# A change to a kernel

A Trainium2 kernel in Tile for eight cores. Each change is traced through the code before it is run; then its result is given, and at the end why.

## The inputs

From the reference program:

~~~python
kernel_name = 'mk_decoder_postln_d1_seqx_r8_bc095a'
~~~

The reference program's inputs, by name, type and shape, before any split over the cores:

~~~text
x: bfloat16 [8, 128, 256]
ctx_512: bfloat16 [8, 128, 64]
L0_attn_in_proj_w: bfloat16 [1024, 256]
L0_attn_conv_w: bfloat16 [512, 4]
L0_attn_x_proj_w: bfloat16 [160, 512]
L0_attn_dt_proj_w: bfloat16 [512, 128]
L0_attn_dt_proj_b: bfloat16 [512]
L0_attn_A_log: bfloat16 [512, 16]
L0_attn_D: bfloat16 [512]
L0_attn_out_proj_w: bfloat16 [256, 512]
L0_xattn_Wq: bfloat16 [2048, 256]
L0_xattn_w_kc_q: bfloat16 [16, 128, 192]
L0_xattn_w_kc_kv: bfloat16 [16, 128, 64]
L0_xattn_W_qr: bfloat16 [16, 192, 64]
L0_xattn_W_kr: bfloat16 [16, 64, 64]
L0_xattn_Wo: bfloat16 [256, 2048]
L0_ffn_w_up: bfloat16 [512, 256]
L0_ffn_w_down: bfloat16 [256, 512]
~~~

## The kernel

This version passes the check below.

~~~python
import ml_dtypes
import numpy as np
import concourse.bass as bass
from concourse import mybir
F32 = mybir.dt.float32
BF = mybir.dt.bfloat16
AF = mybir.ActivationFunctionType
OP = mybir.AluOpType
AX = mybir.AxisListType
bf16 = ml_dtypes.bfloat16
ALL8 = ("core_a", "core_b", "hbm")
EPS = 1e-5
MAGIC = 12582912.0
def input_shard_spec():
    return {
        "x": (None, ALL8, None),
        "L0_xattn_Wq": (ALL8, None),
        "L0_xattn_w_kc_q": (ALL8, None, None),
        "L0_xattn_w_kc_kv": (ALL8, None, None),
        "L0_xattn_W_qr": (ALL8, None, None),
        "L0_xattn_W_kr": (ALL8, None, None),
        "L0_xattn_Wo": (None, ALL8),
    }
def _rope(length, dim):
    inv = 1.0 / 10000.0 ** (np.arange(0, dim, 2, dtype=np.float32) / dim)
    f = np.arange(length, dtype=np.float32)[:, None] * inv[None, :]
    return np.repeat(np.sin(f), 2, axis=-1), np.repeat(np.cos(f), 2, axis=-1)
def _consts():
    ident = np.eye(128, dtype=np.float32)
    h = np.array([[1.0]])
    while h.shape[0] < 512:
        h = np.block([[h, h], [h, -h]])
    had = h.reshape(4, 128, 512).transpose(1, 0, 2)
    selc = np.zeros((16, 16, 128), np.float32)
    for n in range(16):
        selc[n, n] = 1.0
    selm = np.zeros((128, 8, 128), np.float32)
    for g in range(2):
        for l in range(8):
            selm[64 * g + l, l] = 1.0
    s, c = _rope(128, 192)
    lo = np.concatenate([np.arange(96), np.arange(32)])
    mid = np.arange(32, 96)
    own = [lo, lo + 96, np.concatenate([mid, mid + 96])]
    swp = [lo + 96, lo, np.concatenate([mid + 96, mid])]
    sgn = [np.ones(128), -np.ones(128), np.concatenate([np.ones(64), -np.ones(64)])]
    tabq = np.zeros((8, 128, 2, 3, 8, 16), np.float32)
    for r in range(8):
        sb, cb = s[16 * r:16 * r + 16], c[16 * r:16 * r + 16]
        for k in range(3):
            tabq[r, :, 0, k] = cb[:, own[k]].T[:, None, :]
            tabq[r, :, 1, k] = (sgn[k][None, :] * sb[:, swp[k]]).T[:, None, :]
    s, c = _rope(128, 64)
    sk = s.copy()
    sk[:, :32] = -s[:, :32]
    tabk = np.stack([c, sk], axis=1)
    return (ident.astype(bf16), had.astype(bf16), selc.astype(bf16), selm.astype(bf16),
            tabq.reshape(8 * 128, 768).astype(bf16), tabk.astype(bf16))
def kernel(tc, ins, outs):
    nc = tc.nc
    V, S, G, T = nc.vector, nc.scalar, nc.gpsimd, nc.tensor
    out = outs[0]
    x, ctx = ins["x"], ins["ctx_512"]
    c_ident, c_had, c_selc, c_selm, c_tabq, c_tabk = _consts()
    d_ident = nc.inline_tensor(c_ident, name="c_ident")
    d_had = nc.inline_tensor(c_had, name="c_had")
    d_selc = nc.inline_tensor(c_selc, name="c_selc")
    d_selm = nc.inline_tensor(c_selm, name="c_selm")
    d_tabq = nc.inline_tensor(c_tabq, name="c_tabq")
    d_tabk = nc.inline_tensor(c_tabk, name="c_tabk")
    with tc.sbuf_pool(name="w", bufs=1) as W, tc.sbuf_pool(name="s3", bufs=3) as S3, \
            tc.psum_pool(name="pm", bufs=6) as PM, tc.psum_pool(name="py", bufs=1) as PY, \
            tc.psum_pool(name="pb", bufs=1) as PB:
        def sb(name, shape, dt=BF, tag=None):
            return W.tile(shape, dt, name=name, tag=tag or name)
        def bank(dt=F32):
            return PM.tile([128, 512 if dt == F32 else 1024], dt, name="bank", tag="bank")
        def bgbank(dt=F32):
            return PB.tile([128, 512 if dt == F32 else 1024], dt, name="bgbank", tag="bgbank")
        wz = sb("wz", [128, 512])
        V.memset(wz[:], 0.0)
        xt = sb("xt", [128, 256])
        nc.sync.dma_start(xt[:], x[:, :, :].rearrange("l b d -> (l b) d"))
        ident = sb("ident", [128, 128])
        nc.scalar.dma_start(ident[:], d_ident[:, :])
        win = sb("win", [128, 8, 256])
        win_src = ins["L0_attn_in_proj_w"][:, :].rearrange("(c p) d -> p c d", p=128)
        nc.sync.dma_start(win[:, 0:4, :], win_src[:, 0:4, :])
        convw = sb("convw", [128, 4, 4])
        nc.scalar.dma_start(convw[:], ins["L0_attn_conv_w"][:, :].rearrange("(c p) k -> p c k", p=128))
        alog = sb("alog", [128, 4, 16])
        nc.scalar.dma_start(alog[:], ins["L0_attn_A_log"][:, :].rearrange("(c p) n -> p c n", p=128))
        nc.sync.dma_start(win[:, 4:8, :], win_src[:, 4:8, :])
        wx = sb("wx", [128, 512])
        nc.sync.dma_start(wx[:], ins["L0_attn_x_proj_w"][0:128, :])
        wdt = sb("wdt", [128, 4, 128])
        nc.sync.dma_start(wdt[:], ins["L0_attn_dt_proj_w"][:, :].rearrange("(c p) r -> p c r", p=128))
        biasw = sb("biasw", [128, 512])
        V.memset(biasw[:], 0.0)
        wxb = sb("wxb", [128, 512])
        V.memset(wxb[:], 0.0)
        nc.sync.dma_start(wxb[0:32, :], ins["L0_attn_x_proj_w"][128:160, :])
        nc.sync.dma_start(biasw[0:1, :], ins["L0_attn_dt_proj_b"][:].unsqueeze(0))
        wqr = sb("wqr", [96, 2, 2, 64])
        for hf in range(2):
            nc.sync.dma_start(wqr[:, hf], ins["L0_xattn_W_qr"][:, 96 * hf:96 * hf + 96, :].rearrange("g q r -> q g r"))
        wkr = sb("wkr", [64, 2, 64])
        nc.sync.dma_start(wkr[:], ins["L0_xattn_W_kr"][:, :, :].rearrange("g d r -> d g r"))
        wo = sb("wo", [128, 2, 256])
        nc.sync.dma_start(wo[:], ins["L0_xattn_Wo"][:, :].rearrange("(t p) k -> p t k", p=128))
        wq = sb("wq", [128, 2, 256])
        nc.sync.dma_start(wq[:], ins["L0_xattn_Wq"][:, :].rearrange("(g k) d -> k g d", g=2))
        wkq = sb("wkq", [128, 2, 192])
        nc.sync.dma_start(wkq[:], ins["L0_xattn_w_kc_q"][:, :, :].rearrange("g k q -> k g q"))
        wkv = sb("wkv", [128, 2, 64])
        nc.sync.dma_start(wkv[:], ins["L0_xattn_w_kc_kv"][:, :, :].rearrange("g k q -> k g q"))
        dvec = sb("dvec", [128, 4])
        nc.sync.dma_start(dvec[:], ins["L0_attn_D"][:].rearrange("(c p) -> p c", p=128))
        selc = sb("selc", [16, 16, 128])
        nc.sync.dma_start(selc[:], d_selc[:, :, :])
        wout = sb("wout", [128, 2, 512])
        nc.sync.dma_start(wout[:], ins["L0_attn_out_proj_w"][:, :].rearrange("(t p) d -> p t d", p=128))
        ctxt = sb("ctxt", [128, 8, 64])
        nc.sync.dma_start(ctxt[:], ctx[:, :, :].rearrange("l k d -> k l d"))
        tabk = sb("tabk", [128, 2, 64])
        nc.sync.dma_start(tabk[:], d_tabk[:, :, :])
        wup = sb("wup", [128, 4, 256])
        nc.sync.dma_start(wup[:], ins["L0_ffn_w_up"][:, :].rearrange("(t p) d -> p t d", p=128))
        wdn = sb("wdn", [128, 2, 512])
        nc.sync.dma_start(wdn[:], ins["L0_ffn_w_down"][:, :].rearrange("(t p) d -> p t d", p=128))
        tabq = sb("tabq", [128, 2, 384])
        pid = nc.sync.partition_id()
        nc.sync.dma_start(tabq[:].rearrange("p a c -> p (a c)"), d_tabq[bass.ds(pid * 128, 128), :])
        selm = sb("selm", [128, 8, 128])
        nc.sync.dma_start(selm[:], d_selm[:, :, :])
        had = sb("had", [128, 4, 512])
        nc.sync.dma_start(had[:], d_had[:, :, :])
        def warm(n, w=512, front=False):
            ps = PY.tile([128, 512], F32, name="psY", tag="psY") if front else bgbank()
            for _ in range(n):
                T.matmul(ps[:, 0:w], wz[:, 0:128], wz[:, 0:w], start=True, stop=True)
        def warm_on(ps, n):
            for _ in range(n):
                T.matmul(ps[:], wz[:, 0:128], wz[:], start=False, stop=True, skip_group_check=True)
        def tpose(src, nblk, n=128, ps=None, o=0):
            ps = ps or bank(BF)
            for t in range(nblk):
                T.transpose(ps[:, o + t * n:o + t * n + n], src[:, t * 128:t * 128 + 128], ident[:])
            return ps
        def flat(t):
            return t.rearrange("p a b -> p (a b)")
        ET = mybir.EngineType
        order = tc.manual_schedule(engines={ET.PE, ET.DVE, ET.Activation, ET.Pool})
        order.__enter__()
        dum = sb("dum", [128, 1], F32)
        xpad = sb("xpad", [128, 4, 176])
        V.memset(xpad[:, :, 0:48], 0.0)
        xpal = sb("xpal", [128, 4, 176])
        V.memset(xpal[:, :, 0:48], 0.0)
        ones = sb("ones", [128, 128])
        V.memset(ones[:], 1.0)
        mhalf = sb("mhalf", [128, 1], F32)
        G.memset(mhalf[:], -0.5)
        onesf = sb("onesf", [128, 128], F32)
        G.memset(onesf[:], 1.0)
        magic = sb("magic", [128, 1], F32)
        G.memset(magic[:], MAGIC)
        qr0 = sb("qr0", [128, 2, 128])
        qr1 = sb("qr1", [128, 3, 64])
        krb = sb("krb", [128, 128])
        nident = sb("nident", [128, 128])
        G.tensor_scalar(nident[:], ident[:], -1.0, None, OP.mult)
        nm = [sb("nm%d" % hf, [128, 64]) for hf in range(2)]
        for t in (qr0, qr1, krb, nm[0], nm[1]):
            G.memset(t[:], 0.0)
        kv1 = sb("kv1", [128, 8, 80])
        G.memset(kv1[:, :, 64:80], 1.0)
        warm(7, front=True)
        aexp = sb("aexp", [128, 64], F32)
        xT = sb("xT", [128, 2, 128])
        winT = sb("winT", [128, 2, 2, 512])
        def win_transposed(half, t, e):
            ps = bank(BF)
            for c in range(4):
                T.transpose(ps[:, c * 128:c * 128 + 128], win[:, half * 4 + c, t * 128:t * 128 + 128], ident[:])
            if e is V:
                V.tensor_copy(winT[:, half, t], ps[:, 0:512])
            else:
                S.copy(winT[:, half, t], ps[:, 0:512])
        def in_proj(half, cs=range(4)):
            ps = bank()
            for c in cs:
                for t in range(2):
                    T.matmul(ps[:, (c - cs[0]) * 128:(c - cs[0]) * 128 + 128], winT[:, half, t, c * 128:c * 128 + 128], xT[:, t, :],
                             start=(t == 0), stop=(t == 1))
            return ps
        cdiag = sb("cdiag", [128, 4, 4, 128])
        def conv_diag(e, c):
            e.tensor_tensor(cdiag[:, c], ident[:].unsqueeze(1).to_broadcast([128, 4, 128]),
                            convw[:, c, :].unsqueeze(2).to_broadcast([128, 4, 128]), OP.mult)
        adiag = sb("adiag", [128, 4, 16, 128])
        aneg = sb("aneg", [128, 64])
        def a_diag(e, idx):
            for i in idx:
                e.tensor_scalar(adiag[:, i // 16, i % 16, :], ident[:], aexp[:, i:i + 1], -1.0, OP.mult, OP.mult)
        def a_diag_act(idx):
            for i in idx:
                S.activation(adiag[:, i // 16, i % 16, :], nident[:], AF.Copy, scale=aexp[:, i:i + 1])
        ps = tpose(xt, 2)
        V.tensor_copy(flat(xT[:]), ps[:, 0:256])
        for t in range(2):
            win_transposed(0, t, V if t == 0 else S)
        warm(2, front=True)
        S.activation(aexp[:], flat(alog[:]), AF.Exp)
        G.tensor_scalar(aneg[:], aexp[:], -1.0, None, OP.mult)
        conv_diag(G, 3)
        conv_diag(V, 0)
        conv_diag(V, 1)
        a_diag(G, range(1, 48, 2))
        psxs = [in_proj(0, (0, 1)), in_proj(0, (2, 3))]
        psxc = [bank(), bank()]
        def split_x(h):
            pxin = psxs[h][:, 0:256].rearrange("p (c t) -> p c t", c=2)
            S.copy(xpad[:, 2 * h:2 * h + 2, 48:176], pxin)
            V.tensor_tensor(xpal[:, 2 * h:2 * h + 2, 48:176], pxin, xpad[:, 2 * h:2 * h + 2, 48:176], OP.subtract)
        def conv(h, i, src):
            for c in range(2):
                for k in range(4):
                    T.matmul(psxc[h][:, c * 128:c * 128 + 128], cdiag[:, 2 * h + c, k, :],
                             src[:, 2 * h + c, k * 16:k * 16 + 128],
                             start=(k == 0 and i == 0 and c == 0), stop=(k == 3 and i == 1), skip_group_check=True)
        split_x(0)
        conv_diag(V, 2)
        split_x(1)
        S.activation(dum[:], mhalf[:], AF.Silu)
        conv(0, 0, xpad)
        conv(0, 1, xpal)
        win_transposed(1, 0, V)
        a_diag(V, range(0, 6, 2))
        conv(1, 0, xpad)
        conv(1, 1, xpal)
        wxT = sb("wxT", [128, 4, 160])
        u = sb("u", [128, 4, 128])
        uf = sb("uf", [128, 4, 128], F32)
        ul = sb("ul", [128, 4, 128])
        def silu_u(h):
            S.activation(flat(u[:, 2 * h:2 * h + 2]), psxc[h][:, 0:256], AF.Silu)
            S.activation(flat(uf[:, 2 * h:2 * h + 2]), psxc[h][:, 0:256], AF.Silu)
        def low_u(h):
            V.tensor_tensor(ul[:, 2 * h:2 * h + 2], uf[:, 2 * h:2 * h + 2], u[:, 2 * h:2 * h + 2], OP.subtract)
        silu_u(0)
        a_diag_act(range(40, 44, 2))
        win_transposed(1, 1, V)
        ps = bank(BF)
        for c in range(4):
            T.transpose(ps[:, c * 256:c * 256 + 128], wx[:, c * 128:c * 128 + 128], ident[:])
            T.transpose(ps[:, c * 256 + 128:c * 256 + 256], wxb[:, c * 128:c * 128 + 128], ident[:])
        low_u(0)
        V.tensor_copy(wxT[:], ps[:].rearrange("p (c k) -> p c k", c=4)[:, :, 0:160])
        silu_u(1)
        a_diag_act(range(44, 46, 2))
        psz = in_proj(1)
        low_u(1)
        wdtT = sb("wdtT", [128, 512])
        ps = tpose(flat(wdt[:]), 4)
        V.tensor_copy(wdtT[:], ps[:, 0:512])
        send = sb("send", [128, 1536])
        every = sb("every", [128, 8, 1536])
        foldT = sb("foldT", [128, 768])
        wk = wkq[:].rearrange("p g (h q) -> p g h q", h=2)
        def fold_q(t, ps):
            lq = wq[:, :, t * 128:t * 128 + 128]
            T.matmul(ps[:, 0:256].rearrange("p (h q) -> p h q", h=2)[:, :, 0:96], lq[:, 0], wk[:, 0],
                     start=True, stop=True, skip_group_check=True)
            T.matmul(ps[:, 0:256].rearrange("p (h q) -> p h q", h=2)[:, :, 96:128], lq[:, 1], wk[:, 1, :, 0:32],
                     start=False, stop=True, skip_group_check=True)
            T.matmul(ps[:, 256:384].rearrange("p (h q) -> p h q", h=2), lq[:, 1], wk[:, 1, :, 32:96],
                     start=False, stop=True, skip_group_check=True)
            return ps
        zs = sb("zs", [128, 4, 128])
        S.activation(flat(zs[:]), psz[:], AF.Silu)
        S.activation(dum[:], mhalf[:], AF.Softplus)
        a_diag(V, range(6, 12, 2))
        bcr = sb("bcr", [16, 256], F32)
        bcT = sb("bcT", [16, 128], F32)
        psr = bank()
        psdt = bank()
        psbc = bank()
        for c in range(4):
            T.matmul(psr[:, 0:128], wxT[:, c, 0:128], u[:, c, :], start=(c == 0), stop=False)
        for c in range(4):
            T.matmul(psdt[:, c * 128:c * 128 + 128], biasw[:, c * 128:c * 128 + 128], ones[:], start=(c == 0), stop=False,
                     skip_group_check=True)
        for c in range(4):
            T.matmul(psbc[:, 0:16], u[:, c, :], wxT[:, c, 128:144], start=(c == 0), stop=(c == 3))
        for c in range(4):
            T.matmul(psr[:, 0:128], wxT[:, c, 0:128], ul[:, c, :], start=False, stop=(c == 3))
        psft = bgbank(BF)
        for hf in range(2):
            T.transpose(psft[:, hf * 96:hf * 96 + 96], wqr[:, hf].rearrange("q g r -> q (g r)"), ident[0:96, 0:96])
        T.transpose(psft[:, 192:256], wkr[:].rearrange("d g r -> d (g r)"), ident[0:64, 0:64])
        for g in range(2):
            for t in range(2):
                T.transpose(psft[:, 256 + g * 256 + t * 128:256 + g * 256 + t * 128 + 128],
                            wo[:, t, g * 128:g * 128 + 128], ident[:])
        S.copy(foldT[:], psft[:, 0:768])
        dtr = sb("dtr", [128, 128])
        V.tensor_copy(dtr[:], psr[:, 0:128])
        dtl = sb("dtl", [128, 128])
        V.tensor_tensor(dtl[:], psr[:, 0:128], dtr[:], OP.subtract)
        delta = sb("delta", [128, 4, 128])
        for i, src in enumerate((dtr, dtl)):
            for c in range(4):
                T.matmul(psdt[:, c * 128:c * 128 + 128], wdtT[:, c * 128:c * 128 + 128], src[:], start=False, stop=(i == 1),
                         skip_group_check=True)
        for j in (1, 0):
            for i, src in enumerate((u, ul)):
                for c in range(4):
                    T.matmul(psbc[0:16, 128 + 128 * j:256 + 128 * j], wxT[:, c, 128 + 16 * j:144 + 16 * j], src[:, c, :],
                             start=(c == 0 and i == 0), stop=(c == 3 and i == 1))
        a_diag(V, range(12, 30, 2))
        cT = sb("cT", [16, 128])
        V.tensor_copy(cT[:], psbc[0:16, 256:384])
        btok = sb("btok", [128, 16])
        V.tensor_copy(btok[:], psbc[:, 0:16])
        bdiag = sb("bdiag", [128, 8, 16, 16])
        def b_diag(e, l):
            e.tensor_tensor(bdiag[:, l], btok[:].unsqueeze(2).to_broadcast([128, 16, 16]),
                            ident[:, l * 16:l * 16 + 16].unsqueeze(1).to_broadcast([128, 16, 16]), OP.mult)
        S.activation(flat(delta[:]), psdt[:], AF.Softplus)
        S.activation(dum[:], mhalf[:], AF.Exp)
        du = sb("du", [128, 4, 128])
        V.tensor_tensor(du[:], delta[:], u[:], OP.mult)
        cb = sb("cb", [128, 8, 16, 16])
        cps = {}
        def c_evac(q, e):
            dst = cb[:, :, q * 4:q * 4 + 4, :].rearrange("p l n b -> p n l b")
            src = cps[q][:].rearrange("p (n l b) -> p n l b", n=4, l=8)
            if e is S:
                S.copy(dst, src)
            else:
                V.tensor_copy(dst, src)
        def c_bcast(q, e, ps):
            for j in range(4):
                T.matmul(ps[:, j * 128:j * 128 + 128], selc[:, q * 4 + j, :], cT[:], start=(j == 0), stop=True,
                         skip_group_check=True)
            cps[q] = ps
            if e is not None:
                c_evac(q, e)
        LH = ((1, 4), (4, 8))
        dA = [[sb("dA%d%d" % (p, i), [128, b - a, 2, 16, 16]) for i, (a, b) in enumerate(LH)] for p in range(2)]
        def decay(i, k, ps=None):
            l0, l1 = LH[i]
            nt = 16 * (l1 - l0)
            p, c, q = k // 4, (k // 2) % 2, k % 2
            ps = ps or bank()
            for j in range(8):
                T.matmul(ps[:, j * nt:j * nt + nt], adiag[:, 2 * p + c, 8 * q + j, :],
                         delta[:, 2 * p + c, 16 * l0:16 * l1], start=True, stop=True)
            S.activation(dA[p][i][:, :, c, 8 * q:8 * q + 8, :].rearrange("p l n b -> p n l b"),
                         ps[:, 0:8 * nt].rearrange("p (n l b) -> p n l b", n=8, l=l1 - l0), AF.Exp)
        def decay_direct(i, k, e, tag):
            l0, l1 = LH[i]
            p, c, q = k // 4, (k // 2) % 2, k % 2
            nt = 16 * (l1 - l0)
            t = sb("ex%d%d" % (i, k), [128, 8, nt], F32, tag=tag)
            e.tensor_tensor(t[:], aneg[:, (2 * p + c) * 16 + 8 * q:(2 * p + c) * 16 + 8 * q + 8].unsqueeze(2).to_broadcast([128, 8, nt]),
                            delta[:, 2 * p + c, 16 * l0:16 * l1].unsqueeze(1).to_broadcast([128, 8, nt]), OP.mult)
            return t
        def decay_exp(i, k, t):
            l0, l1 = LH[i]
            p, c, q = k // 4, (k // 2) % 2, k % 2
            S.activation(dA[p][i][:, :, c, 8 * q:8 * q + 8, :].rearrange("p l n b -> p n l b"),
                         t[:].rearrange("p n (l b) -> p n l b", l=l1 - l0), AF.Exp)
        def pybank():
            return PY.tile([128, 512], F32, name="psY", tag="psY")
        YG = ((1, 3), (3, 5), (5, 7), (7, 8))
        pcs = [sb("pc%d" % i, [128, 4, 16, b - a, 16]) for i, (a, b) in enumerate(YG)]
        hps = [[None] * 8, [None] * 8]
        hsb = [[None] * 8, [None] * 8]
        prs = [[None] * 8, [None] * 8]
        duT = sb("duT", [128, 512])
        def dbu(p, l):
            ps = bank()
            for c in range(2):
                T.matmul(ps[:, c * 256:c * 256 + 256], duT[:, (2 * p + c) * 128:(2 * p + c) * 128 + 128],
                         bdiag[:, l].rearrange("p n b -> p (n b)"), start=(c == 0), stop=(l == 0 and c == 1),
                         skip_group_check=True)
            hps[p][l] = ps
        def carry(p, l):
            T.matmul(hps[p][l][:], ident[:], prs[p][l][:], start=False, stop=True, skip_group_check=True)
        def evac(p, l):
            h = S3.tile([128, 512], BF, name="h", tag="h%d" % p)
            S.copy(h[:], hps[p][l][:])
            hsb[p][l] = h
        def product(p, l):
            i = 0 if l < LH[0][1] else 1
            pr = S3.tile([128, 512], BF, name="pr", tag="pr%d" % p)
            src = hsb[p][l - 1] or hps[p][l - 1]
            V.tensor_tensor(pr[:], dA[p][i][:, l - LH[i][0]].rearrange("p c n b -> p (c n b)"), src[:], OP.mult)
            prs[p][l] = pr
        def ymul(p, l):
            yi = [k for k, (a, b) in enumerate(YG) if a <= l < b][0]
            for c in range(2):
                e = V if p == 0 or l >= 6 else G
                e.tensor_tensor(pcs[yi][:, 2 * p + c, :, l - YG[yi][0], :],
                                prs[p][l][:, c * 256:c * 256 + 256].rearrange("p (n b) -> p n b", n=16),
                                cb[:, l], OP.mult)
        def ysum(yi, ns):
            a, b = YG[yi]
            for n in ns:
                T.matmul(psY[:, :, a * 16:b * 16], ident[:], pcs[yi][:, :, n].rearrange("p c l b -> p c (l b)"),
                         start=(yi == 0 and n == 0), stop=(yi == 3 and n == 15), skip_group_check=True)
        ddiag = sb("ddiag", [128, 4, 128])
        dcb = sb("dcb", [128, 4, 128])
        woutT = sb("woutT", [128, 4, 256])
        wsum = sb("wsum", [128, 2], F32)
        wscr = sb("wscr", [128, 1024])
        kvc = sb("kvc", [128, 8, 64])
        kvs = sb("kvs", [128, 8, 64])
        def fold_m(ps):
            qr1f = flat(qr1[:])
            for k, lhs in enumerate((qr0[:, 0], qr0[:, 1], qr1f[:, 0:128], qr1f[:, 64:192])):
                T.matmul(ps[:, k * 128:k * 128 + 128], lhs, krb[:], start=True, stop=True)
            S.copy(send[:, 768:1280], ps[:])
        def fold_v(ps):
            for g in range(2):
                T.matmul(ps[64 * g:64 * g + 64, 0:256], wkv[:, g, :], foldT[:, g * 256 + 256:g * 256 + 512], start=True, stop=True)
            S.copy(send[:, 1280:1536], ps[:, 0:256])
        def fold_qs(t, ps):
            ps = fold_q(t, ps)
            S.copy(send[:, t * 384:t * 384 + 384], ps[:, 0:384])
        for k in range(2):
            decay(0, k)
        a_diag(V, (30,))
        b_diag(V, 0)
        warm(3, front=True)
        psd = tpose(flat(du[:]), 4)
        V.tensor_copy(duT[:], psd[:, 0:512])
        a_diag(V, (32, 34))
        V.tensor_copy(bcr[:], psbc[0:16, 128:384])
        a_diag(V, (36, 38, 46))
        ex6 = decay_direct(0, 6, V, "uf")
        b_diag(G, 1)
        b_diag(G, 2)
        decay(0, 2)
        psq0 = fold_q(0, pybank())
        decay(0, 3)
        warm_on(psq0, 1)
        psq1 = fold_q(1, bgbank())
        dbu(0, 0)
        decay(0, 4)
        decay(0, 5)
        product(0, 1)
        ex7 = decay_direct(0, 7, V, "wscr")
        dbu(1, 0)
        warm_on(psq1, 2)
        decay_exp(0, 6, ex6)
        S.copy(send[:, 0:384], psq0[:, 0:384])
        decay_exp(0, 7, ex7)
        S.copy(send[:, 384:768], psq1[:, 0:384])
        pq = foldT[:, 0:192].rearrange("p (h q) -> p h q", h=2)
        G.tensor_copy(qr0[0:64, :, 0:96], pq[0:64])
        G.tensor_copy(qr0[64:128, :, 96:128], pq[64:128, :, 0:32])
        G.tensor_copy(qr1[64:128, 0:2, :], pq[64:128, :, 32:96])
        G.tensor_copy(qr1[64:128, 2, :], pq[64:128, 0, 32:96])
        for g in range(2):
            G.tensor_copy(krb[64 * g:64 * g + 64, 64 * g:64 * g + 64], foldT[64 * g:64 * g + 64, 192:256])
        for l in range(3, 7):
            b_diag(G, l)
        G.tensor_tensor(bcT[:], bcr[:, 0:128], bcr[:, 128:256], OP.mult)
        fold_v(bank())
        dbu(0, 1)
        carry(0, 1)
        c_bcast(0, S, pybank())
        fold_m(bgbank())
        fold_gather = tc.collective(replica_groups=[list(range(8))], shared_outs=[every[:]], sems=1)
        cc = fold_gather.__enter__()
        (recv,) = cc.sems
        cc.remote_dma_broadcast_einops(every[:], send[:], remote_sem=recv, repeat="R p f -> S p R f")
        ex6 = decay_direct(1, 6, G, "uf")
        ex7 = decay_direct(1, 7, G, "wscr")
        product(1, 1)
        c_bcast(1, V, bank())
        dbu(1, 1)
        carry(1, 1)
        c_bcast(2, S, bank())
        product(0, 2)
        c_bcast(3, V, bank())
        decay(1, 0, pybank())
        dbu(0, 2)
        decay(1, 1, bgbank())
        carry(0, 2)
        dbu(1, 2)
        product(1, 2)
        carry(1, 2)
        ymul(0, 1)
        ymul(1, 1)
        decay_exp(1, 6, ex6)
        decay(1, 2)
        decay(1, 3, pybank())
        decay_exp(1, 7, ex7)
        dbu(0, 3)
        product(0, 3)
        carry(0, 3)
        decay(1, 4, bgbank())
        dbu(1, 3)
        product(1, 3)
        carry(1, 3)
        ymul(0, 2)
        ymul(1, 2)
        decay(1, 5, pybank())
        dbu(0, 4)
        dbu(1, 4)
        product(0, 4)
        carry(0, 4)
        psY = PY.tile([128, 4, 128], F32, name="psY", tag="psY")
        ysum(0, range(0, 8))
        ymul(0, 3)
        ymul(1, 3)
        product(1, 4)
        carry(1, 4)
        dbu(0, 5)
        dbu(1, 5)
        pscb = bgbank()
        T.matmul(pscb[:, 0:128], onesf[0:16, :], bcT[:], start=True, stop=True)
        product(0, 5)
        carry(0, 5)
        V.tensor_tensor(dcb[:], du[:], pscb[:, 0:128].unsqueeze(1).to_broadcast([128, 4, 128]), OP.mult)
        evac(0, 5)
        dbu(0, 6)
        ysum(0, range(8, 16))
        product(1, 5)
        carry(1, 5)
        dbu(1, 6)
        ymul(0, 4)
        ymul(1, 4)
        product(0, 6)
        carry(0, 6)
        evac(0, 6)
        product(1, 6)
        carry(1, 6)
        S.activation(wscr[:], flat(wup[:]), AF.Abs, accum_out=wsum[:, 0:1])
        ymul(0, 5)
        ymul(1, 5)
        ymul(0, 6)
        product(0, 7)
        ymul(1, 6)
        product(1, 7)
        for t in range(2):
            ps = bank(BF)
            for c in range(4):
                T.transpose(ps[:, c * 128:c * 128 + 128], wout[:, t, c * 128:c * 128 + 128], ident[:])
            S.copy(woutT[:, :, t * 128:t * 128 + 128], ps[:, 0:512].rearrange("p (c k) -> p c k", c=4))
        ysum(1, range(16))
        S.activation(wscr[:], flat(wdn[:]), AF.Abs, accum_out=wsum[:, 1:2])
        G.tensor_tensor(ddiag[:], ident[:].unsqueeze(1).to_broadcast([128, 4, 128]),
                        dvec[:].unsqueeze(2).to_broadcast([128, 4, 128]), OP.mult)
        ymul(0, 7)
        ymul(1, 7)
        G.tensor_tensor(kvc[:], ctxt[:], tabk[:, 0:1, :].to_broadcast([128, 8, 64]), OP.mult)
        G.tensor_tensor(kvs[:, :, 0:32], ctxt[:, :, 32:64], tabk[:, 1:2, 0:32].to_broadcast([128, 8, 32]), OP.mult)
        G.tensor_tensor(kvs[:, :, 32:64], ctxt[:, :, 0:32], tabk[:, 1:2, 32:64].to_broadcast([128, 8, 32]), OP.mult)
        G.tensor_tensor(kv1[:, :, 0:64], kvc[:], kvs[:], OP.add)
        cc.wait_inc(recv, 16, acquire=[every[:]])
        fold_gather.__exit__(None, None, None)
        ysum(2, range(16))
        for c in range(4):
            T.matmul(psY[:, c, :], ddiag[:, c, :], u[:, c, :], start=False, stop=False, skip_group_check=True)
        T.matmul(flat(psY[:]), ident[:], flat(dcb[:]), start=False, stop=False, skip_group_check=True)
        ysum(3, range(16))
        yg = sb("yg", [128, 4, 128])
        for k in range(2):
            V.tensor_tensor(yg[:, 2 * k:2 * k + 2], psY[:, 2 * k:2 * k + 2], zs[:, 2 * k:2 * k + 2], OP.mult)
        def layernorm(src, dst, name):
            st = sb(name + "st", [128, 6], F32)
            mv = sb(name + "mv", [128, 2], F32)
            V.bn_stats(st[:], src)
            V.bn_aggr(mv[:], st[:])
            ve = sb(name + "ve", [128, 1], F32)
            rstd = sb(name + "rs", [128, 1], F32)
            V.tensor_scalar(ve[:], mv[:, 1:2], EPS, None, OP.add)
            G.tensor_tensor(rstd[:], ve[:], mhalf[:], OP.pow)
            V.tensor_scalar(dst, src, mv[:, 0:1], rstd[:], OP.subtract, OP.mult)
        pso = bank()
        T.matmul(pso[:, 0:256], ident[:], xt[:], start=True, stop=False)
        for c in range(4):
            T.matmul(pso[:, 0:256], yg[:, c, :], woutT[:, c, :], start=False, stop=(c == 3))
        kvT = sb("kvT", [128, 8, 128])
        for lh in range(2):
            ps = bank(BF)
            for j in range(4):
                for g in range(2):
                    T.transpose(ps[64 * g:64 * g + 64, j * 128:j * 128 + 128], kv1[:, lh * 4 + j, 0:64], ident[:])
            S.copy(flat(kvT[:, lh * 4:lh * 4 + 4]), ps[:, 0:512])
        pss = bank()
        T.matmul(pss[:, 0:2], onesf[:], wsum[:], start=True, stop=True)
        warm(3)
        x1 = sb("x1", [128, 256])
        layernorm(pso[:, 0:256], x1[:], "l1")
        ps = tpose(x1, 2)
        x1T = sb("x1T", [128, 2, 128])
        V.tensor_copy(flat(x1T[:]), ps[:, 0:256])
        wsc = sb("wsc", [128, 2], F32)
        V.tensor_scalar(wsc[:], pss[:, 0:2], 1.0 / 131072.0, EPS, OP.mult, OP.max)
        thr = sb("thr", [128, 2], F32)
        nthr = sb("nthr", [128, 2], F32)
        V.tensor_scalar(thr[:], wsc[:], 0.5, None, OP.mult)
        V.tensor_scalar(nthr[:], wsc[:], -0.5, None, OP.mult)
        tern = []
        for i, w in enumerate((wup, wdn)):
            wf = flat(w[:])
            qa = sb("qa%d" % i, [128, 1024])
            qb = sb("qb%d" % i, [128, 1024], tag="qbt")
            G.tensor_scalar(qa[:], wf, thr[:, i:i + 1], None, OP.is_gt)
            G.tensor_scalar(qb[:], wf, nthr[:, i:i + 1], None, OP.is_lt)
            G.tensor_tensor(qa[:], qa[:], qb[:], OP.subtract)
            tern.append(qa)
        qkvT = sb("qkvT", [128, 8, 8, 16])
        qcs = [None] * 8
        psks = [None, None]
        def q_big(r):
            ps = bank()
            for k in range(3):
                for t in range(2):
                    T.matmul(ps[:, k * 128:k * 128 + 128], every[:, r, t * 384 + k * 128:t * 384 + k * 128 + 128],
                             x1T[:, t, :], start=(t == 0), stop=(t == 1))
            qb = S3.tile([128, 384], BF, name="qb")
            S.copy(qb[:], ps[:, 0:384])
            qc = S3.tile([128, 384], BF, name="qc")
            V.tensor_tensor(qc[:], qb[:], tabq[:, 0], OP.mult)
            qs = S3.tile([128, 384], BF, name="qs")
            V.tensor_tensor(qs[:], qb[:], tabq[:, 1], OP.mult)
            qcs[r] = (qc, qs)
        def q_key(r):
            half, hp = r // 4, r % 4
            if hp == 0:
                psks[half] = PY.tile([128, 512], F32, name="psY", tag="psY") if half == 0 else bgbank()
            qc, qs = qcs[r]
            terms = ((qc, 0, 0), (qc, 1, 1), (qc, 2, 2), (qs, 0, 1), (qs, 1, 0), (qs, 2, 3))
            for i, (src, k, m) in enumerate(terms):
                T.matmul(psks[half][:, hp * 128:hp * 128 + 128], every[:, r, 768 + m * 128:768 + m * 128 + 128],
                         src[:, k * 128:k * 128 + 128], start=(i == 0), stop=(i == 5))
            if hp == 3:
                S.copy(qkvT[:, :, half * 4:half * 4 + 4, :].rearrange("p l a b -> p a l b"),
                       psks[half][:].rearrange("p (a l b) -> p a l b", a=4, l=8))
        nmT = [sb("nmT%d" % hf, [64, 128]) for hf in range(2)]
        def row_scores(hf):
            pr2 = [bank(), bank()]
            for j in range(4):
                for lh in range(2):
                    l = lh * 4 + j
                    for g in range(2):
                        T.matmul(pr2[lh][64 * g:64 * g + 64, j * 128:j * 128 + 128],
                                 qkvT[64 * g:64 * g + 64, l, hf * 4:hf * 4 + 4, :].rearrange("p a b -> p (a b)"),
                                 kvT[64 * g:64 * g + 64, l, :], start=True, stop=True)
            return pr2
        def row_max(hf, lh, ps):
            V.tensor_reduce(nm[hf][:, lh * 4:lh * 4 + 4], ps[:].rearrange("p (l k) -> p l k", l=4),
                            AX.X, OP.max, negate=True)
        def max_t(hf, ps):
            T.transpose(ps[0:64, 0:128], nm[hf][:], ident[:])
            V.tensor_copy(nmT[hf][:], ps[0:64, 0:128])
        q_big(0)
        q_big(1)
        for r in range(8):
            if r + 2 < 8:
                q_big(r + 2)
            q_key(r)
            if r == 5:
                rows = row_scores(0)
                row_max(0, 0, rows[0])
            if r == 6:
                row_max(0, 1, rows[1])
        def key_scores(lh):
            pr2 = [bank(), bank()]
            for j in range(4):
                l = lh * 4 + j
                for g in range(2):
                    T.matmul(pr2[g][:, j * 128:j * 128 + 128], kvT[64 * g:64 * g + 64, l, :],
                             qkvT[64 * g:64 * g + 64, l].rearrange("p a b -> p (a b)"), start=(j == 0), stop=False,
                             skip_group_check=True)
            return pr2
        def less_max(lh, pr2):
            for j in range(4):
                l = lh * 4 + j
                for g in range(2):
                    for hf in range(2):
                        T.matmul(pr2[g][:, j * 128 + hf * 64:j * 128 + hf * 64 + 64], selm[0:64, l, :],
                                 nmT[hf][:, 64 * g:64 * g + 64], start=False, stop=True, skip_group_check=True)
            for g in range(2):
                S.activation(flat(pT[:, g, lh * 4:lh * 4 + 4, :]), pr2[g][:], AF.Exp)
        pT = sb("pT", [128, 2, 8, 128], tag="pc0")
        max_t(0, PY.tile([128, 1024], BF, name="psYb", tag="psY"))
        rows = row_scores(1)
        keys = [key_scores(0)]
        keys.append(key_scores(1))
        warm(2)
        row_max(1, 0, rows[0])
        row_max(1, 1, rows[1])
        max_t(1, PY.tile([128, 1024], BF, name="psYb", tag="psY"))
        warm(1)
        less_max(0, keys[0])
        less_max(1, keys[1])
        ctxr = sb("ctxr", [128, 8, 2, 64], tag="pc3")
        rsum = sb("rsum", [128, 4, 4], F32)
        ctxn = sb("ctxn", [128, 8, 8, 16], tag="pc2")
        pvs = []
        def ctx_norm(i):
            V.tensor_tensor(ctxr[:, (i // 2) * 4:(i // 2) * 4 + 4, i % 2, :], pvs[i][:, :, 0:64],
                            rsum[:, i, :].unsqueeze(2).to_broadcast([128, 4, 64]), OP.mult)
        def ctx_t(lh):
            ps = bgbank(BF) if lh else PY.tile([128, 1024], BF, name="psYb", tag="psY")
            for j in range(4):
                T.transpose(ps[:, j * 128:j * 128 + 128], ctxr[:, lh * 4 + j].rearrange("p g d -> p (g d)"), ident[:])
            dst = ctxn[:, :, lh * 4:lh * 4 + 4, :].rearrange("p a l b -> p l a b")
            src = ps[:, 0:512].rearrange("p (l a b) -> p l a b", l=4, a=8)
            if lh:
                V.tensor_copy(dst, src)
            else:
                S.copy(dst, src)
        for i in range(4):
            ps = bank()
            pv = ps[:, 0:260].rearrange("p (l k) -> p l k", l=4)
            for j in range(4):
                l = (i // 2) * 4 + j
                T.matmul(pv[:, j, :], pT[:, i % 2, l, :], kv1[:, l, 0:65], start=True, stop=True)
            pvs.append(pv)
            V.reciprocal(rsum[:, i, :], pv[:, :, 64])
            if i == 3:
                ctx_t(0)
                warm(2)
            ctx_norm(i)
        ctx_t(1)
        warm(2, front=True)
        pso = bank()
        T.matmul(pso[:, 0:256], ident[:], x1[:], start=True, stop=False)
        for r in range(8):
            T.matmul(pso[:, 0:256], ctxn[:, r].rearrange("p l b -> p (l b)"), every[:, r, 1280:1536], start=False, stop=(r == 7))
        wT = []
        for i in range(2):
            nt, nj = (4, 2) if i == 0 else (2, 4)
            wt = sb("wT%d" % i, [128, nj, nt * 128])
            ps = bank(BF)
            for j in range(nj):
                for t in range(nt):
                    o = j * nt * 128 + t * 128
                    T.transpose(ps[:, o:o + 128], tern[i][:, t * nj * 128 + j * 128:t * nj * 128 + j * 128 + 128], ident[:])
            S.copy(flat(wt[:]), ps[:])
            wT.append(wt)
        wupT, wdnT = wT
        x2 = sb("x2", [128, 256])
        layernorm(pso[:, 0:256], x2[:], "l2")
        ps = tpose(x2, 2)
        x2T = sb("x2T", [128, 2, 128])
        V.tensor_copy(flat(x2T[:]), ps[:, 0:256])
        psf = bank()
        for j in range(2):
            T.matmul(psf[:, 0:256], x2T[:, j, :], had[:, j, 0:256], start=(j == 0), stop=(j == 1))
        warm(5)
        m1 = sb("m1", [128, 4], F32)
        V.tensor_reduce(m1[:, 0:1], psf[:, 0:256], AX.X, OP.max, apply_absolute_value=True)
        V.tensor_scalar(m1[:, 1:2], m1[:, 0:1], 16.0 * EPS, 1.0 / 127.0, OP.max, OP.mult)
        V.reciprocal(m1[:, 2:3], m1[:, 1:2])
        tq = sb("tq", [128, 256], F32)
        V.tensor_scalar(tq[:], psf[:, 0:256], m1[:, 2:3], MAGIC, OP.mult, OP.add)
        q1 = sb("q1", [128, 256])
        V.tensor_scalar(q1[:], tq[:], MAGIC, 127.0, OP.subtract, OP.min)
        cs = sb("cs", [128, 4], F32)
        G.tensor_scalar(cs[:, 0:1], m1[:, 1:2], wsc[:, 0:1], 1.0 / 16.0, OP.mult, OP.mult)
        G.tensor_tensor(cs[:, 1:2], cs[:, 0:1], cs[:, 0:1], OP.mult)
        G.tensor_scalar(cs[:, 2:3], cs[:, 1:2], 1.0 / float(np.sqrt(512.0)), None, OP.mult)
        G.tensor_scalar(cs[:, 3:4], cs[:, 2:3], wsc[:, 1:2], None, OP.mult)
        ps = tpose(q1, 2)
        q1T = sb("q1T", [128, 2, 128])
        V.tensor_scalar(flat(q1T[:]), ps[:, 0:256], -127.0, None, OP.max)
        rl = sb("rl", [128, 512], F32, tag="uf")
        r2 = sb("r2", [128, 4, 128])
        for k in range(2):
            psh = bank()
            for f in range(2):
                for j in range(2):
                    o = (2 * k + f) * 128
                    T.matmul(psh[:, f * 128:f * 128 + 128], wupT[:, j, o:o + 128], q1T[:, j, :], start=(j == 0), stop=(j == 1))
            if k == 0:
                epsc = sb("epsc", [128, 2], F32)
                V.reciprocal(epsc[:, 1:2], cs[:, 2:3])
                V.tensor_scalar(epsc[:, 0:1], epsc[:, 1:2], EPS, None, OP.mult)
            S.activation(rl[:, 256 * k:256 * k + 256], psh[:, 0:256], AF.Relu)
            V.tensor_tensor(flat(r2[:, 2 * k:2 * k + 2]), rl[:, 256 * k:256 * k + 256], rl[:, 256 * k:256 * k + 256], OP.mult)
        warm(2)
        psy = [bank(), bank()]
        for k in range(2):
            for f in range(4):
                T.matmul(psy[k][:, 0:256], r2[:, f, :], had[:, f, 256 * k:256 * k + 256], start=(f == 0), stop=(f == 3))
        warm(4)
        mx = sb("mx", [128, 4], F32)
        V.tensor_reduce(mx[:, 0:1], psy[0][:, 0:256], AX.X, OP.max, apply_absolute_value=True)
        V.tensor_scalar(mx[:, 1:2], mx[:, 0:1], epsc[:, 0:1], None, OP.max)
        V.tensor_reduce(mx[:, 2:3], psy[1][:, 0:256], AX.X, OP.max, apply_absolute_value=True)
        V.tensor_scalar(mx[:, 3:4], mx[:, 2:3], mx[:, 1:2], 1.0 / 127.0, OP.max, OP.mult)
        msc = sb("msc", [128, 1], F32)
        V.reciprocal(msc[:], mx[:, 3:4])
        osc = sb("osc", [128, 1], F32)
        G.tensor_scalar(osc[:], mx[:, 3:4], cs[:, 3:4], None, OP.mult)
        ty = sb("ty", [128, 512], F32, tag="wscr")
        q2 = sb("q2", [128, 512])
        S.activation(ty[:, 256:512], psy[1][:, 0:256], AF.Identity, bias=magic[:], scale=msc[:])
        V.tensor_scalar(ty[:, 0:256], psy[0][:, 0:256], msc[:], MAGIC, OP.mult, OP.add)
        q2T = sb("q2T", [128, 4, 128])
        for k in range(2):
            V.tensor_scalar(q2[:, 256 * k:256 * k + 256], ty[:, 256 * k:256 * k + 256], MAGIC, 127.0, OP.subtract, OP.min)
        for k in range(2):
            ps = tpose(q2[:, 256 * k:256 * k + 256], 2)
            V.tensor_scalar(flat(q2T[:, 2 * k:2 * k + 2]), ps[:, 0:256], -127.0, None, OP.max)
        psd = bank()
        for f in range(4):
            T.matmul(psd[:, 0:256], q2T[:, f, :], wdnT[:, f, :], start=(f == 0), stop=(f == 3))
        x3 = sb("x3", [128, 256], F32)
        V.scalar_tensor_tensor(x3[:], psd[:, 0:256], osc[:], x2[:], OP.mult, OP.add)
        mine = sb("mine", [128, 256])
        layernorm(x3[:], mine[:], "l3")
        order.__exit__(None, None, None)
        gat = sb("gat", [64, 16, 256])
        with tc.collective(replica_groups=[list(range(8))], shared_outs=[gat[:]], sems=1) as cc:
            (recv,) = cc.sems
            cc.remote_dma_broadcast_einops(gat[:], mine[:], remote_sem=recv, repeat="R (l b) d -> S (l R) b d", sizes={"l": 8})
            cc.wait_inc(recv, 16, acquire=[gat[:]])
        flat_out = out[:, :, :].rearrange("l (r b) d -> (l r) b d", r=8)
        nc.sync.dma_start(flat_out[0:32], gat[0:32])
        nc.scalar.dma_start(flat_out[32:64], gat[32:64])
~~~

## The check

Each version is built for the chip and then run in the instruction-level simulator with its race detector on. The run must end, and the outputs must be finite and agree with the reference within bounds. A version can fail by a data race, a semaphore race, a deadlock, NaN or inf, wrong values, a read of memory that it has not written, or a refusal by the build. The simulator fills memory that was never written with NaN and refuses most reads of bytes that still belong to an earlier tile. Tile gives a tile its slot at its first write; tiles of one tag take their slots in the order in which the code first writes them, while other ready work may be reordered; a deadlock over slots is found when the kernel is built.

## Change 1, to the kernel above

~~~diff
--- before.py
+++ after.py
@@ -667,10 +667,9 @@
             if r + 2 < 8:
                 q_big(r + 2)
             q_key(r)
-            if r == 5:
+            if r == 6:
                 rows = row_scores(0)
                 row_max(0, 0, rows[0])
-            if r == 6:
                 row_max(0, 1, rows[1])
         def key_scores(lh):
             pr2 = [bank(), bank()]
@@ -681,27 +680,30 @@
                              qkvT[64 * g:64 * g + 64, l].rearrange("p a b -> p (a b)"), start=(j == 0), stop=False,
                              skip_group_check=True)
             return pr2
-        def less_max(lh, pr2):
+        def less_max(hf, lh, pr2):
             for j in range(4):
                 l = lh * 4 + j
                 for g in range(2):
-                    for hf in range(2):
-                        T.matmul(pr2[g][:, j * 128 + hf * 64:j * 128 + hf * 64 + 64], selm[0:64, l, :],
-                                 nmT[hf][:, 64 * g:64 * g + 64], start=False, stop=True, skip_group_check=True)
+                    T.matmul(pr2[g][:, j * 128 + hf * 64:j * 128 + hf * 64 + 64], selm[0:64, l, :],
+                             nmT[hf][:, 64 * g:64 * g + 64], start=False, stop=True, skip_group_check=True)
+        def softexp(lh, pr2):
             for g in range(2):
                 S.activation(flat(pT[:, g, lh * 4:lh * 4 + 4, :]), pr2[g][:], AF.Exp)
         pT = sb("pT", [128, 2, 8, 128], tag="pc0")
-        max_t(0, PY.tile([128, 1024], BF, name="psYb", tag="psY"))
         rows = row_scores(1)
         keys = [key_scores(0)]
+        max_t(0, PY.tile([128, 1024], BF, name="psYb", tag="psY"))
         keys.append(key_scores(1))
-        warm(2)
         row_max(1, 0, rows[0])
+        less_max(0, 0, keys[0])
+        less_max(0, 1, keys[1])
         row_max(1, 1, rows[1])
         max_t(1, PY.tile([128, 1024], BF, name="psYb", tag="psY"))
         warm(1)
-        less_max(0, keys[0])
-        less_max(1, keys[1])
+        less_max(1, 0, keys[0])
+        softexp(0, keys[0])
+        less_max(1, 1, keys[1])
+        softexp(1, keys[1])
         ctxr = sb("ctxr", [128, 8, 2, 64], tag="pc3")
         rsum = sb("rsum", [128, 4, 4], F32)
         ctxn = sb("ctxn", [128, 8, 8, 16], tag="pc2")
@@ -729,7 +731,7 @@
             V.reciprocal(rsum[:, i, :], pv[:, :, 64])
             if i == 3:
                 ctx_t(0)
-                warm(2)
+                warm(1)
             ctx_norm(i)
         ctx_t(1)
         warm(2, front=True)
~~~

### Trace

1. The diff, in order.
 (a) The `if r == 5` block becomes `if r == 6`: `row_scores(0)`, `row_max(0, 0, ...)` and `row_max(0, 1, ...)` all run in trip 6. Touched: two "bank" slots, `qkvT`, `kvT`, `nm[0]`.
 (b) `less_max` takes `hf` and loses its inner loop and its activations; a new `softexp(lh, pr2)` holds the activations. Touched: key-score banks, `selm`, `nmT`, `pT`.
 (c) `max_t(0, ...)` moves behind `key_scores(0)`: tag "psY", `nm[0]`, `nmT[0]`.
 (d) `warm(2)` after `key_scores(1)` goes: tag "bgbank".
 (e) `less_max(0, 0)` and `less_max(0, 1)` are placed between the two `row_max(1, ...)` calls; `less_max(1, lh)` and `softexp(lh)` alternate at the end.
 (f) `warm(2)` becomes `warm(1)` at `i == 3`: "bgbank".

2. Hunk (a), data. Does `row_scores(0)` find its inputs written? It reads `qkvT[..., l, 0:4, :]`. These come from `q_key(3)`, where `hp == 3` and `half == 0` run `S.copy(qkvT[:, :, half * 4:half * 4 + 4, :]...)`. Trip 6 is later than trip 3, and `kvT` was written before the loop. `nm[0]` gets columns 0..3 from `row_max(0, 0)` and 4..7 from `row_max(0, 1)`; columns 8..63 are zero from `G.memset(t[:], 0.0)`. The transpose in `max_t` reads all 64 columns, and every one of them is written.

3. Hunk (a), slots. PM has six slots with tag "bank". Trip 5 issues `q_big(7)`, the last one because r + 2 = 8 fails in trip 6. In the old code the rows banks were taken in trip 5 after `q_key(5)`, hence after `q_big(7)`. In the new code they are taken in trip 6, also after `q_big(7)`; `q_key` takes no "bank" slot, using "psY" for half 0 and "bgbank" for half 1. The first-write order is therefore `q_big(7)`, rows0 ×2, rows1 ×2, keys0 ×2, keys1 ×2, then four pv banks.

4. Can that order cycle under `manual_schedule`, where PE, DVE, Activation and Pool keep written order? rows0, rows1 and keys0 fill six slots once the q_big banks are evacuated by `S.copy(qb[:], ...)`, and those copies are written earlier. keys1 needs two slots: rows0 is released by `row_max(0, 0)` and `row_max(0, 1)`. Both stand earlier on DVE and wait only on `row_scores(0)`, which is earlier on PE. The first two pv banks need rows1, freed by `row_max(1, 0)` and `row_max(1, 1)`. These are written before pv and wait only for `row_scores(1)`. The next two pv banks need keys0, freed by `softexp(0)`, also earlier. No slot waits for a release that is written after it.

5. Hunk (c), tag "psY", one slot. Users in order: `psks[0]`, `max_t(0)`, `max_t(1)`, `ctx_t(0)`, then `warm(2, front=True)`. `psks[0]` is last read by the trip-3 `S.copy`. The `max_t(0)` tile is last read by `V.tensor_copy(nmT[0][:], ...)`; the second psYb tile first writes in `max_t(1)`, which is later on PE. Does anything that this copy needs lie behind `max_t(1)` on PE or DVE? It needs the transpose and, ahead of it on DVE, the two `row_max(0, ...)` reads; all are earlier. The order of users is the one it was.

6. Hunk (d), tag "bgbank", one slot. Users: `psks[1]` (written in trips 4 to 7, read by the `S.copy` at r = 7), `warm(1)`, the `warm(1)` of hunk (f), `ctx_t(1)`. Did the removed `warm(2)` carry a wait that something else used? Its matmuls wrote a scratch tile that nobody reads. `row_scores(1)` and `key_scores(0)` read `qkvT` half 1 and so depend on the `S.copy` themselves through Tile's access history. These filler matmuls have no consumer, and those two reads wait for the `S.copy` themselves, so no order is lost here.

7. Hunk (b), accumulation. Per bank `pr2[g]`, `key_scores` issues four matmuls of 128 columns over 128 partitions; j = 0 has `start=True`, j = 1..3 have `start=False`. By the Trainium skill's page on PSUM, the first clears the bits over the whole bank in the quadrants written, so j = 1..3 overwrite and set theirs. Old: for each j, g, columns j*128+0..63 with hf 0 and 64..127 with hf 1. New: `less_max(0, lh)` does j = 0: 0..63, j = 1: 128..191, j = 3: 384..447; `less_max(1, lh)` does 64..127, 192..255, 448..511. All 512 columns get exactly one subtraction, with `start=False` onto set bits.

8. Does anything clear those bits between the two halves? Between `less_max(0, 0)` and `less_max(1, 0)` PE runs `less_max(0, 1)` into the keys1 banks, the two-byte transpose of `max_t(1)` into "psY", and `warm(1)` with `start=True` into "bgbank". The clear, and the transpose's clear, cover only their own 2 KiB bank. keys0, keys1, psY and bgbank are four disjoint sets of live tiles, so the partial sums keep their bits. The `stop=True` on the hf = 0 pieces changes nothing: the same page says the last-matmul flag has no observable effect, and `skip_group_check=True` is given on each.

9. Could the exponential read too early? `softexp(0, keys[0])` comes after `less_max(1, 0)` in the text and reads whole banks, so its dependencies include both hf passes. `softexp(1)` likewise follows `less_max(0, 1)` and `less_max(1, 1)`. While ACT reads the keys0 banks, PE writes the keys1 banks in `less_max(1, 1)`: different banks, no collision.

10. Are the negated maxima ready for the hoisted passes? `less_max(0, lh)` reads `nmT[0]` only, all 64 rows by 128 columns of it, written by `max_t(0)` before. `nmT[1]` is read only after `max_t(1)`, whose `nm[1]` columns 0..7 come from `row_max(1, 0)` and `row_max(1, 1)`, both above it. `less_max(0, 1)` follows `key_scores(1)`, whose j = 0 matmul clears that bank. Operand shapes are unchanged: `selm[0:64, l, :]` and a 64-column slice of `nmT`.

11. Names and calls. All four `less_max` calls pass three arguments and `softexp` passes two; `pT` is bound before the first `softexp` call. `rows` holds rows0 for both `row_max(0, ...)` calls and is rebound afterwards. `pT` on tag "pc0" is still first written by the exponentials, long after `ysum(0)` read `pcs[0]`. No SBUF tile is added. In hunk (f) the filler count falls by one; the tile is still written before release.

12. Weighing. No slot cycle, no unwritten byte and no unordered access was found, and each score receives the same terms in the same order. The riskiest new access is the second half, `less_max(1, 0, keys[0])`, adding into banks left partly finished across a transpose and a `start=True` filler; separate psY and bgbank tiles close it, and `softexp(0, keys[0])` placed after it closes the read. The forecast is a pass.

Verdict before the run: it passes the check (chance of passing: 94 in 100).

### Result

The version failed with a data race.

~~~text
concourse.bass_interp.WorkerRaceCondition: Worker process crashed during simulation: 1 (exit code 1), 2 (exit code 1), 3 (exit code 1), 4 (exit code 1), 5 (exit code 1), 6 (exit code 1), 7 (exit code 1), 8 (exit code 1)
Worker 1 raised bass_rust.PsumBankConflict: PSUM bank conflict (core 0): PE WRITE(bank_1165) and the earlier PE WRITE(bank_1165) both use PSUM bank 2, partitions 0-31, and nothing orders them: the earlier instruction is PE instruction #1114 and engine PE is only synchronized with PE instructions through #1098. PSUM collision: two Tensor Engine matmuls from different row tiles (stationary operands at SBUF partitions 64 and 0, tiling mode 64x128) write the same PSUM bank quadrant (partitions 0-127 and 0-127) without ordering. The PE array runs different row tiles of one tiling mode concurrently; [cut]
Prior Instruction I-1173 :  PE Matmult out=[dt.float32@bank_1165_set+384:[[512, 128], [1, 128]]] in=[dt.bfloat16@qkvT_953_set+66432:[[1024, 64], [1, 128]], dt.bfloat16@kvT_895_set+66432:[[1024, 64], [1, 128]]] start_tensor_calc=False stop_tensor_calc=False tile_size=(64, 128) tile_position=(64, 0) ldweights=False  layer=timed_kernel
Current Instruction I-1184 :  PE Matmult out=[dt.float32@bank_1165_set:[[512, 128], [1, 64]]] in=[dt.bfloat16@nmT0_954_set+64:[[128, 64], [1, 64]], dt.bfloat16@selm_163_set+512:[[1024, 64], [1, 128]]] start_tensor_calc=False stop_tensor_calc=True tile_size=(64, 128) tile_position=(0, 0) ldweights=False  layer=timed_kernel
Prior Instruction Traceback:
File "kernel.py", line 696, in kernel
keys.append(key_scores(1))
File "kernel.py", line 679, in key_scores
T.matmul(pr2[g][:, j * 128:j * 128 + 128], kvT[64 * g:64 * g + 64, l, :],
~~~

## Trying a fix

The prior write, I-1173, is the last matmul of `key_scores(1)`: l = 7, g = 1, stationary `kvT` at partition 64, column 384. The current one, I-1184, is `less_max(0, 1, keys[1])`, l = 4, g = 1, stationary `selm` at partition 0, same bank_1165. Queue order does not separate these row tiles. PE waits for `nmT[0]`, whose transpose hunk (c) put before `key_scores(1)`; #1098 is likely that transpose, against #1114. Previously `less_max(0, keys[0])` waited for `nmT[1]` first, transposed after all key scores; hunk (e) hoisted the hf = 0 passes past that wait. A repair can supply a completion wait covering `key_scores(1)`. Transposing `nm[0]` after it does so for both keys banks and keeps both passes hoisted. The message is cut.

~~~diff
--- before.py
+++ after.py
@@ -693,6 +693,6 @@
         rows = row_scores(1)
         keys = [key_scores(0)]
+        keys.append(key_scores(1))
         max_t(0, PY.tile([128, 1024], BF, name="psYb", tag="psY"))
-        keys.append(key_scores(1))
         row_max(1, 0, rows[0])
         less_max(0, 0, keys[0])
~~~

The first `less_max(0, 0)` matmul now waits for the `nmT[0]` copy, which waits for a transpose queued behind both `key_scores` calls, so both g = 1 banks are covered. The `less_max(1, lh)` passes stay behind `max_t(1)`. The keys1 slots need only the `row_max(0, ...)` releases, earlier on DVE; "bank" and "psY" orders and space are unchanged. A second fault hidden by the first remains possible, but none shows in the recount. Chance of passing: 93 in 100.

The patched version passed the check.

The run confirms that moving `max_t(0)` behind `key_scores(1)` removes the report and hides no second fault in this check; the patched version was not run on a chip. It cures the fault, giving up overlap of `key_scores(1)` with the `nmT[0]` copy. "hunk (c) put before": it stood there already. "waited for `nmT[1]` first": `nmT[0]` came first. No hunk is proven alone.

## Why change 1 failed

The Trainium skill's PSUM page gives the deciding rule: TensorE writes from different row tiles of one tiling mode must not meet unordered in one bank and quadrant. Before the change, every g = 1 matmul of `less_max` came after the `nmT[1]` wait; the g = 0 matmul ahead of it shared its bank's row tile. The page reports error 1004 for overlapping writes. Nine matmuls lie between this pair, so overlap on a chip is unclear.

The trace in hindsight. No step visited row tiles. Step 8 asked only what clears bits between the two halves, and step 9 compared only ACT with PE ("different banks, no collision"). Step 10 noted "Operand shapes are unchanged" without reading the start partitions 64 and 0. PE order was assumed enough between two PE writes into one bank.

`kvT[64 * g:64 * g + 64, l, :]` beside `selm[0:64, l, :]`, into the same `pr2[g]`, showed the need for a wait or an explicit drain. Keys0 were covered even in the failing version, since `key_scores(0)` precedes `max_t(0)` there; the patched version puts `key_scores(1)` before it as well.

Step 12's "no unordered access was found" is therefore false. It also named `less_max(1, 0, keys[0])` as the riskiest new access, while the fault lies in `less_max(0, 1, keys[1])`. Step 6 stands as far as it goes: `warm(2)` carried no wait that protected this pair. The slot counts in steps 3 to 5 and the column count in step 7 hold on recount, though step 7's lists leave out the pieces of j = 2, columns 256..319 and 320..383.

To carry over. When matmuls or the waits between them are moved, compare the start partitions of the stationary operands of all writers of one PSUM bank and quadrant. Where the row tiles of one tiling mode differ, find, before the later write, an explicit drain or a wait that covers the earlier write itself or a PE matmul or transpose after it.
